# A change to a kernel

A Trainium2 kernel in Tile. Each change is traced through the code before it is run; then its result is given, and at the end why.

## The reference

~~~python
import numpy as np
import jax
import jax.numpy as jnp
def _softmax(x, axis=-1):
    return jax.nn.softmax(x, axis=axis)
def _gelu(x):
    return jax.nn.gelu(x, approximate=True)
def _silu(x):
    return jax.nn.silu(x)
def _sigmoid(x):
    return jax.nn.sigmoid(x)
def _layernorm(x, axis=-1, eps=1e-05):
    m = jnp.mean(x, axis=axis, keepdims=True)
    v = jnp.var(x, axis=axis, keepdims=True)
    return (x - m) / jnp.sqrt(v + eps)
def _scatter_add(tgt, idx, src, axis=0):
    return tgt.at[idx].add(src)
def _segment_sum(src, seg, n):
    return jax.ops.segment_sum(src, seg, n)
kernel_name = 'mk_flamingo_gated_d1_seqx_r4_7792cc'
def setup_inputs(seed: int=0):
    np.random.seed(seed)
    _w = jnp.asarray
    def _rec_inputs():
        import jax
        import jax.numpy as jnp
        _rk = jax.random.key(seed)
        x = -0.0003929 + 0.9999 * jax.random.normal(jax.random.fold_in(_rk, 1), (16, 128, 1024), jnp.float32)
        _lenS = 128 - jax.random.randint(jax.random.fold_in(_rk, 7), (16,), 0, max(1, 128 // 4) + 1, jnp.int32)
        _lenS2 = 128 - jax.random.randint(jax.random.fold_in(_rk, 8), (16,), 0, max(1, 128 // 4) + 1, jnp.int32)
        _ctx_4096P = jax.random.normal(jax.random.fold_in(_rk, 11), (16, 16, 1024), jnp.float32)
        _ctx_4096c = jax.random.dirichlet(jax.random.fold_in(_rk, 511), 0.3 * jnp.ones((16,), jnp.float32), (16, 128))
        _ctx_4096t = jnp.einsum('bsk,bkd->bsd', _ctx_4096c, _ctx_4096P)
        _ctx_4096t = _ctx_4096t * jax.lax.rsqrt(jnp.mean(jnp.square(_ctx_4096t)) + 1e-12) * 0.953939
        ctx_4096 = 2.81802e-05 + 1.00001 * (_ctx_4096t + 0.3 * jax.random.normal(jax.random.fold_in(_rk, 611), (16, 128, 1024), jnp.float32))
        _g = jax.random.normal(jax.random.fold_in(_rk, 9001), (2, 1), jnp.float32)
        _g = jnp.sign(_g) * jnp.maximum(jnp.abs(_g), 1.0) + (_g == 0) * 1.0
        g_xattn = _g[0]
        g_ffn = _g[1]
        return (x, ctx_4096, g_xattn, g_ffn)
    x, ctx_4096, g_xattn, g_ffn = _rec_inputs()
    def _L0_xattn_setup():
        import jax, jax.numpy as jnp
        import numpy as np
        EMBED = 1024
        HEADS = 32
        GROUP = 4
        KV_HEADS = HEADS // GROUP
        HEAD_DIM = EMBED // HEADS
        B, S = (2, 512)
        key = jax.random.key(seed)
        ks = jax.random.split(key, 7)
        scale = 0.02
        return {'queries': jax.random.normal(ks[0], (B, S, EMBED), dtype=jnp.float32), 'keys': jax.random.normal(ks[1], (B, S, EMBED), dtype=jnp.float32), 'values': jax.random.normal(ks[2], (B, S, EMBED), dtype=jnp.float32), 'Wq': jax.random.normal(ks[3], (EMBED, EMBED), dtype=jnp.float32) * scale, 'Wk': jax.random.normal(ks[4], (EMBED, KV_HEADS * HEAD_DIM), dtype=jnp.float32) * scale, 'Wv': jax.random.normal(ks[5], (EMBED, KV_HEADS * HEAD_DIM), dtype=jnp.float32) * scale, 'Wo': jax.random.normal(ks[6], (EMBED, EMBED), dtype=jnp.float32) * scale}
    _L0_xattn_all = _L0_xattn_setup()
    _L0_xattn_in = {k: v for k, v in _L0_xattn_all.items() if k in ('Wq', 'Wk', 'Wv', 'Wo')}
    del _L0_xattn_all
    def _L0_ffn_setup():
        import jax, jax.numpy as jnp
        import numpy as np
        D = 1024
        F = 2752
        B, S = (4, 512)
        key = jax.random.key(seed)
        k_x, k_g, k_u, k_d = jax.random.split(key, 4)
        scale = 0.02
        return {'x': jax.random.normal(k_x, (B, S, D), dtype=jnp.float32), 'W_gate': jax.random.normal(k_g, (F, D), dtype=jnp.float32) * scale, 'W_up': jax.random.normal(k_u, (F, D), dtype=jnp.float32) * scale, 'W_down': jax.random.normal(k_d, (D, F), dtype=jnp.float32) * scale}
    _L0_ffn_all = _L0_ffn_setup()
    _L0_ffn_in = {k: v for k, v in _L0_ffn_all.items() if k in ('W_gate', 'W_up', 'W_down')}
    del _L0_ffn_all
    return {'x': x, 'ctx_4096': ctx_4096, 'g_xattn': g_xattn, 'g_ffn': g_ffn, 'L0_xattn_Wq': _L0_xattn_in['Wq'], 'L0_xattn_Wk': _L0_xattn_in['Wk'], 'L0_xattn_Wv': _L0_xattn_in['Wv'], 'L0_xattn_Wo': _L0_xattn_in['Wo'], 'L0_ffn_W_gate': _L0_ffn_in['W_gate'], 'L0_ffn_W_up': _L0_ffn_in['W_up'], 'L0_ffn_W_down': _L0_ffn_in['W_down']}
def reference(x, ctx_4096, g_xattn, g_ffn, L0_xattn_Wq, L0_xattn_Wk, L0_xattn_Wv, L0_xattn_Wo, L0_ffn_W_gate, L0_ffn_W_up, L0_ffn_W_down):
    import jax
    import jax.numpy as jnp
    def _L0_xattn_ref(queries, keys, values, Wq, Wk, Wv, Wo):
        import jax, jax.numpy as jnp
        import numpy as np
        EMBED = 1024
        HEADS = 32
        GROUP = 4
        KV_HEADS = HEADS // GROUP
        HEAD_DIM = EMBED // HEADS
        B, S = (2, 512)
        b, s, _ = queries.shape
        q = (queries @ Wq).reshape(b, s, KV_HEADS, GROUP, HEAD_DIM)
        k = (keys @ Wk).reshape(b, s, KV_HEADS, HEAD_DIM)
        v = (values @ Wv).reshape(b, s, KV_HEADS, HEAD_DIM)
        scale = 1.0 / jnp.sqrt(jnp.asarray(HEAD_DIM, dtype=q.dtype))
        scores = jnp.einsum('bqhgd,bkhd->bhgqk', q, k) * scale
        attn = jax.nn.softmax(scores, axis=-1)
        out = jnp.einsum('bhgqk,bkhd->bqhgd', attn, v)
        out = out.reshape(b, s, EMBED)
        return out @ Wo
    def _L0_ffn_ref(x, W_gate, W_up, W_down):
        import jax, jax.numpy as jnp
        import numpy as np
        D = 1024
        F = 2752
        B, S = (4, 512)
        out_shape = x.shape[:-1] + (W_down.shape[0],)
        xt = x.reshape(-1, x.shape[-1])
        up = xt @ W_up.T
        gate = jax.nn.silu(xt @ W_gate.T)
        y = gate * up @ W_down.T
        return y.reshape(out_shape)
    x = x + jnp.tanh(g_xattn[0]) * _L0_xattn_ref(_layernorm(x, axis=-1), ctx_4096, ctx_4096, L0_xattn_Wq, L0_xattn_Wk, L0_xattn_Wv, L0_xattn_Wo)
    x = x + jnp.tanh(g_ffn[0]) * _L0_ffn_ref(_layernorm(x, axis=-1), L0_ffn_W_gate, L0_ffn_W_up, L0_ffn_W_down)
    return x
_drawn_inputs = setup_inputs
def setup_inputs(seed=0):
    import zlib
    import numpy as np
    out = dict(_drawn_inputs(seed))
    spreads = {}
    factors = {}
    for name, (base, spread) in spreads.items():
        noise = np.random.default_rng([zlib.crc32(name.encode()), seed]).standard_normal(out[name].shape)
        drawn = base * np.exp(spread * noise) if base else spread * noise
        out[name] = jnp.asarray(drawn.astype(out[name].dtype))
    for name, factor in factors.items():
        out[name] = (out[name] * factor).astype(out[name].dtype)
    return out
~~~

## The kernel

This version passes the check below.

~~~python
import math
from contextlib import ExitStack
import concourse.bass as bass
import concourse.tile as tile
from concourse import bass_isa, mybir
from concourse._compat import with_exitstack
from concourse.bass import ts
from concourse.masks import make_identity
F32 = mybir.dt.float32
F32R = mybir.dt.float32r
AF = mybir.ActivationFunctionType
ALU = mybir.AluOpType
PSUM = bass.MemoryType.PSUM
DRAM = bass.MemoryType.DRAM
P = 128
NTOK = 2048
D = 1024
KT = D // P
FF = 2752
NFT = 22
KV = 8
G = 4
HD = 32
TB = 512
ONES = 16
VW = 2 * HD + ONES
NBLK = NTOK // TB
BPB = TB // P
EPS = 1e-5
SCALE = 1.0 / math.sqrt(HD)
KQ = KT // 2
NGRP = NTOK // (2 * TB)
CHUNKS = (range(0, 8), range(8, 16), range(16, 22))
BANK = {1: "x", 2: "y", 3: "z", 4: "x", 5: "z", 6: "x", 7: "x"}
ORDER = (1, 5, 6, 2, 7, 3, 4)
QUARTERS = ("m6", "m7", "m3", "m4")
MOST, REST, ALL = slice(0, TB // 2), slice(TB // 2, TB), slice(0, TB)
FIRST = ((1, ALL), (2, ALL), (6, MOST), (5, MOST), (7, MOST), (5, REST), (6, REST), (7, REST), (3, ALL), (4, ALL))
LEAD = 27
RATE = 1.08
@with_exitstack
def flamingo_kernel(ctx: ExitStack, tc: tile.TileContext, x, ctxt, gx, gf, wqkv, wo, wgu, wd, out):
    nc = tc.nc
    def pool(name, side=None, space=None):
        kw = {"name": name, "bufs": 1}
        if side:
            kw["side"] = side
        if space:
            kw["space"] = space
        return tc.tile_pool(**kw)
    cst = ctx.enter_context(pool("cst", "left"))
    dr = ctx.enter_context(pool("dr", None, DRAM))
    mA = ctx.enter_context(pool("mA", "right"))
    fx = ctx.enter_context(pool("fx", "right"))
    ident = cst.tile([P, P], F32, name="ident")
    make_identity(nc, ident)
    mhalf = cst.tile([P, 1], F32, name="mhalf")
    nc.gpsimd.memset(mhalf, -0.5)
    gate = cst.tile([P, 2], F32, name="gate")
    nc.scalar.dma_start(gate[:, 0:1], gx.partition_broadcast(P))
    nc.scalar.dma_start(gate[:, 1:2], gf.partition_broadcast(P))
    tg = cst.tile([P, 3], F32, name="tg")
    def gates():
        nc.scalar.activation(tg[:, 0:2], gate, AF.Tanh)
        nc.vector.tensor_scalar(tg[:, 2:3], tg[:, 1:2], -1.0, None, ALU.mult)
    qd, kd, vd = ([None] * NBLK for _ in range(3))
    for t in range(NBLK):
        qd[t] = dr.tile([KV // 2, 2, HD, 2 * G, TB], F32, name=f"qd{t}")
        kd[t] = dr.tile([3, HD, KV, TB], F32, name=f"kd{t}")
        vd[t] = dr.tile([TB, KV * VW], F32, name=f"vd{t}")
    od, rd, x1d = ([None] * (NTOK // P) for _ in range(3))
    for b in range(NTOK // P):
        od[b] = dr.tile([KV // 2, VW, 2, G, P], F32, name=f"od{b}")
        rd[b] = dr.tile([KV // 2, 2, G, P], F32, name=f"rd{b}")
        x1d[b] = dr.tile([P, D], F32, name=f"x1d{b}")
    hd = [[dr.tile([BPB, P, len(c), 2 * P], F32, name=f"hd{i}{g}") for g in range(NGRP)] for i, c in enumerate(CHUNKS)]
    def f32(a):
        return a.bitcast(F32)
    def split(h, l, src):
        nc.scalar.copy(h, src)
        nc.vector.tensor_tensor(l, src, f32(h), ALU.subtract)
    def mm3(ps, lh, ll, rh, rl, first, last):
        nc.tensor.matmul(ps, lh, rh, start=first, stop=False)
        nc.tensor.matmul(ps, lh, rl, start=False, stop=False)
        nc.tensor.matmul(ps, ll, rh, start=False, stop=last)
    def moments(st, i, half):
        if st is None:
            st = cst.tile([P, 2, 6], F32, name="bst", tag="bst", bufs=2)
        nc.vector.bn_stats(st[:, i, :], half)
        return st
    rs_ = cst.tile([P, NTOK // P], F32, name="rs_")
    nb_ = cst.tile([P, NTOK // P], F32, name="nb_")
    def layernorm(st, b):
        mv = cst.tile([P, 2], F32, name="mv", tag="mv", bufs=2)
        nc.vector.bn_aggr(mv, st)
        ve = cst.tile([P, 1], F32, name="ve", tag="ve", bufs=2)
        nc.vector.tensor_scalar(ve, mv[:, 1:2], EPS, None, ALU.add)
        nm = cst.tile([P, 1], F32, name="nm", tag="nm", bufs=2)
        nc.vector.tensor_scalar(nm, mv[:, 0:1], -1.0, None, ALU.mult)
        rs, nb = rs_[:, b : b + 1], nb_[:, b : b + 1]
        nc.gpsimd.tensor_tensor(rs, ve, mhalf, ALU.pow)
        nc.gpsimd.tensor_tensor(nb, nm, rs, ALU.mult)
        return rs, nb
    def projections(pp, early, ps_, quarters, hooks):
        seq = [(g, u) for g in range(NGRP) for u in (8, 9, 10, 11, *range(8))]
        ready, at, raws = [], [0], {}
        def room(g=1):
            if g == 0:
                return early.tile([P, D], F32, name="first", tag="first", bufs=8)
            return pp.tile([P, D], F32, name="raw4", tag="raw4", bufs=4)
        def bank():
            return ps_.tile([P, TB], F32, name="mm", tag="mm", bufs=4)
        def pieces(i):
            return (slice(0, D // 2), slice(D // 2, D)) if i == 0 else (slice(0, D),)
        def wload(i):
            if i < len(seq):
                raws[i] = room()
                for s in pieces(i):
                    nc.sync.dma_start(raws[i][:, s], wqkv[seq[i][1]][:, s])
        def wsplit():
            i = at[0]
            if i < len(seq):
                wh = pp.tile([P, D], F32R, name="wh", tag="wh", bufs=2)
                wl = pp.tile([P, D], F32R, name="wl", tag="wl", bufs=2)
                for s in pieces(i):
                    split(wh[:, s], wl[:, s], raws[i][:, s])
                raws.pop(i)
                ready.append((wh, wl))
                at[0] += 1
                if i >= 3:
                    wload(i + 1)
        ctx_, craws = {}, {}
        def ctx_load(g, i):
            if g < NGRP and i < 2 * KQ:
                a, k = divmod(i, KQ)
                craws[i] = room(g)
                nc.sync.dma_start(
                    craws[i].rearrange("p (k t) -> p k t", k=2),
                    ctxt[ts(k, 2 * P), ts(2 * g + a, TB)].rearrange("(k p) t -> p k t", p=P),
                )
        def ctx_split(g, i):
            if g < NGRP:
                a, k = divmod(i, KQ)
                if k % 2 == 0:
                    n = QUARTERS[2 * a + k // 2]
                    ctx_[g, a, k // 2] = mA.tile([P, 2, KQ, TB], F32R, name=n, tag=n)
                c = ctx_[g, a, k // 2]
                s = slice(2 * (k % 2), 2 * (k % 2) + 2)
                split(c[:, 0, s], c[:, 1, s], craws.pop(i).rearrange("p (k t) -> p k t", k=2))
        xs, xn = {}, {}
        def xn_room():
            e = [
                fx.tile([P, KQ, TB], F32R, name="raw", tag="raw", bufs=2),
                fx.tile([P, KQ, TB], F32R, name="raw", tag="raw", bufs=2),
                fx.tile([P, KQ, TB], F32R, name="sum", tag="sum"),
                fx.tile([P, KQ, TB], F32R, name="sta", tag="sta"),
            ]
            o = [pp.tile([P, KQ, TB], F32R, name=f"xn{i}", tag=f"xn{i}") for i in range(4)]
            return [[z[0:2], z[2:4]] for z in (e, o)]
        def x_load(b, g=0):
            xs[b] = room(g)
            nc.sync.dma_start(xs[b], x[ts(b, P), :])
        def stats(b):
            st = moments(None, 0, xs[b][:, :512])
            layernorm(moments(st, 1, xs[b][:, 512:]), b)
        def normed(b):
            nc.vector.tensor_scalar(xs[b], xs[b], rs_[:, b : b + 1], nb_[:, b : b + 1], ALU.mult, ALU.add)
        def transposed(b):
            x_ = xs.pop(b)
            hl = xn[b // (2 * BPB)][b // BPB % 2]
            for h in range(2):
                pt = bank().rearrange("p (i t) -> p i t", t=P)
                for i in range(4):
                    nc.tensor.transpose(pt[:, i, :], x_[:, ts(4 * h + i, P)], ident)
                split(hl[0][h][:, :, ts(b % BPB, P)], hl[1][h][:, :, ts(b % BPB, P)], pt)
        def evacuate(ps, *dst):
            e = pp.tile([P, 2, TB], F32R, name="e", tag="e", bufs=2)
            split(e[:, 0, :], e[:, 1, :], ps)
            for z in dst:
                src = f32(e[:, : z.shape[0]])
                nc.sync.dma_start(z.rearrange("s d h t -> (d h) s t"), src)
        vt = pp.tile([P, 2, KV, VW], F32R, name="vt")
        one = cst.tile([P, 1], F32, name="one")
        nc.gpsimd.memset(one, 1.0)
        for i in range(2):
            nc.gpsimd.tensor_copy(vt[:, i, :, HD : HD + ONES], one.unsqueeze(2).to_broadcast([P, KV, ONES]))
        def wo_load(i):
            z, k = i // 2, 2 * (i % 2)
            r = KQ * (z % 2) + k
            craws[i] = room()
            nc.sync.dma_start(
                craws[i].rearrange("p (k t) -> p k t", k=2), wo[r : r + 2, :, ts(z // 2, TB)].rearrange("k p d -> p k d")
            )
        def wo_split(i):
            z, k = i // 2, 2 * (i % 2)
            n = QUARTERS[z]
            if k == 0:
                quarters[n] = mA.tile([P, 2, KQ, TB], F32R, name=n, tag=n)
            m = quarters[n]
            split(m[:, 0, k : k + 2], m[:, 1, k : k + 2], craws.pop(i).rearrange("p (k t) -> p k t", k=2))
        todo = {}
        def at_step(g, q, *fns):
            todo.setdefault((g, q), []).extend(fns)
        def step(g, q):
            for fn in todo.pop((g, q), []):
                fn()
        n = 2 * BPB
        QS = 16
        T0 = (11, 12, 13, 14, 16, 17, 18, 19)
        for g in range(NGRP):
            for q in (0, 6, 8, 14, 16, 22, 24, 30, 32, 38, 40, 46):
                at_step(g, q, wsplit)
            for i in range(n):
                b = g * n + i
                if g == 0:
                    q = T0[i]
                    at_step(0, q - 1, lambda b=b: normed(b))
                    at_step(0, q, lambda b=b: transposed(b), lambda b=b: x_load(n + b))
                    at_step(0, QS + 3 + i, lambda b=b: (stats(n + b), xs.pop(n + b)))
                else:
                    q = 2 * i + 2
                    at_step(1, q - 2, lambda b=b: normed(b))
                    at_step(1, q, lambda b=b: transposed(b))
                    if i + 3 < n:
                        at_step(1, q, lambda b=b: x_load(b + 3, 1))
            if g == 0:
                at_step(0, 5, gates)
                for i in range(n):
                    at_step(0, T0[i] - 3, lambda i=i: stats(i))
                for i in range(n):
                    at_step(0, QS + 11 + 2 * i, lambda i=i: ctx_load(1, i))
                    at_step(0, QS + 14 + 2 * i if i < n - 1 else QS + 27, lambda i=i: ctx_split(1, i))
                for i in range(3):
                    at_step(0, QS + 29 + i, lambda b=n + i: x_load(b, 1))
            else:
                for i in range(n):
                    at_step(1, QS - 2 + 2 * i, lambda i=i: wo_load(i))
                    at_step(1, QS + 1 + 2 * i, lambda i=i: wo_split(i))
                for q, fns in hooks.items():
                    at_step(1, QS + q, *fns)
        wload(0)
        for i in range(KQ):
            ctx_load(0, i)
        wload(1)
        for i in range(KQ, n):
            ctx_load(0, i)
        wload(2)
        wload(3)
        wsplit()
        for i in range(KQ):
            ctx_split(0, i)
        for b in range(KQ):
            x_load(b)
        for i in range(KQ, n):
            at_step(0, i - KQ + 1, lambda i=i: ctx_split(0, i), lambda i=i: x_load(i))
        for g in range(NGRP):
            xn[g] = xn_room()
            q = 0
            wk = []
            for a in range(2):
                for f in range(2):
                    if a == 0:
                        wk.append(ready.pop(0))
                    wh, wl = wk[f]
                    ps = bank()
                    for k in range(KT):
                        if k % 4 == 0:
                            step(g, q)
                            q += 1
                        c = ctx_[g, a, k // 4]
                        mm3(
                            ps, wh[:, ts(k, P)], wl[:, ts(k, P)], c[:, 0, k % 4], c[:, 1, k % 4], k == 0, k == KT - 1
                        )
                        if k == 3:
                            yield
                    z = kd[2 * g + a][:, ts(f, HD // 2)]
                    evacuate(ps, z[1:3], z[0:1])
                    yield
            wv = []
            for a in range(2):
                acc = [bank() for _ in range(2)]
                acc = [acc[b // 2][:, ts(b % 2, 256)] for b in range(BPB)]
                for h in range(2):
                    if a == 0:
                        wv.append(ready.pop(0))
                    wh, wl = wv[h]
                    c = ctx_[g, a, h]
                    for b in range(BPB):
                        if b % 2 == 0:
                            step(g, q)
                            q += 1
                        for k in range(KQ):
                            s = ts(k, 256)
                            mm3(
                                acc[b], c[:, 0, k, ts(b, P)], c[:, 1, k, ts(b, P)], wh[:, s], wl[:, s],
                                h == k == b % 2 == 0, h == 1 and k == KQ - 1 and b % 2 == 1,
                            )
                        if b % 2:
                            if h == 1:
                                for i in range(2):
                                    pv = acc[b - 1 + i].rearrange("p (h d) -> p h d", d=HD)
                                    split(vt[:, i, :, HD + ONES :], vt[:, i, :, :HD], pv)
                                nc.sync.dma_start(
                                    vd[2 * g + a][ts(b // 2, 2 * P), :].rearrange("(i p) c -> p i c", p=P),
                                    f32(vt).rearrange("p i h d -> p i (h d)"),
                                )
                            yield
            use = {}
            order = [(f + d, a) for f in (0, 2, 4, 6) for a in range(2) for d in range(2)]
            for f, a in order:
                if f not in use:
                    use[f] = ready.pop(0)
                wh, wl = use[f]
                xh, xl = xn[g][a]
                ps = bank()
                for k in range(KT):
                    h, kk = divmod(k, 4)
                    if kk == 0:
                        step(g, q)
                        q += 1
                    mm3(ps, wh[:, ts(k, P)], wl[:, ts(k, P)], xh[h][:, kk], xl[h][:, kk], k == 0, k == KT - 1)
                    if k == 3:
                        yield
                evacuate(ps, qd[2 * g + a][f // 2, :, ts(f % 2, HD // 2)])
                yield
    def attention(ap, ps_, cells, gap, lags, npr, nq, nb):
        units = [(m, j) for m in range(len(cells)) for j in range(2)]
        ks, vs, qs, ss, pr, mx, ph, pl, po = ({} for _ in range(9))
        done = {}
        later = {}
        def load_k(m):
            if m < len(cells):
                t, c, b = cells[m]
                bt = ts(b, P)
                ks[m] = ap.tile([96, 2, P], F32R, name="ks", tag="ks", bufs=2)
                h = slice(2 * c, 2 * c + 2)
                nc.sync.dma_start(f32(ks[m]), kd[t].rearrange("s d h t -> (s d) h t")[:, h, bt])
        def load_v(m):
            if m < len(cells):
                t, c, b = cells[m]
                vs[m] = ap.tile([P, 2, VW], F32R, name="vta", tag="vta", bufs=2)
                nc.sync.dma_start(
                    f32(vs[m]).rearrange("p h d -> p (h d)"), vd[t][ts(b, P), 2 * c * VW : (2 * c + 2) * VW]
                )
        def load_q(m):
            if m < len(cells):
                t, c, b = cells[m]
                qs[m] = ap.tile([96, 2 * G, P], F32R, name="qs", tag="qs", bufs=nq)
                src = qd[t][c, :, :, :, ts(b, P)]
                nc.sync.dma_start(f32(qs[m][: 2 * HD]), src.rearrange("s d h t -> (s d) h t"))
                nc.sync.dma_start(f32(qs[m][2 * HD :]), src[0])
        def scores(n):
            m, j = units[n]
            ss[n] = ps_.tile([P, TB], F32, name="sc", tag="sc", bufs=nb)
            nc.tensor.matmul(ss[n], ks[m][:, j, :], qs[m][:, ts(j, G)], start=True, stop=True)
            if j == 1:
                ks.pop(m)
                load_k(m + 2)
                qs.pop(m)
                load_q(m + nq)
        def take(n):
            pr[n] = ap.tile([P, TB], F32, name="pr", tag="pr", bufs=npr)
            nc.scalar.copy(pr[n], ss.pop(n))
            mx[n] = ap.tile([P, TB], F32, name="mx", tag="mx")
            nc.gpsimd.partition_all_reduce(mx[n], pr[n], P, bass_isa.ReduceOp.max)
        def shift(n):
            nc.vector.tensor_tensor(pr[n], pr[n], mx.pop(n), ALU.subtract)
        def expo(n):
            nc.scalar.activation(pr[n], pr[n], AF.Exp, scale=SCALE)
            ph[n] = ap.tile([P, TB], F32R, name="ph", tag="ph", bufs=2)
            nc.scalar.copy(ph[n], pr[n])
        def rest(n):
            pl[n] = ap.tile([P, TB], F32R, name="pl", tag="pl", bufs=2)
            nc.vector.tensor_tensor(pl[n], pr.pop(n), f32(ph[n]), ALU.subtract)
        def gather(n):
            m, j = units[n]
            po[n] = ps_.tile([P, TB], F32, name="av", tag="av", bufs=nb)
            nc.tensor.matmul(po[n][:VW], vs[m][:, j, :], ph.pop(n), start=True, stop=False)
            nc.tensor.matmul(po[n][:VW], vs[m][:, j, :], pl.pop(n), start=False, stop=True)
            if j == 1:
                vs.pop(m)
                load_v(m + 2)
        def leave(n, i):
            m, j = units[n]
            t, c, b = cells[m]
            os_ = ap.tile([VW, G, P], F32, name="os", tag="os", bufs=nb)
            copy = nc.vector.tensor_copy if gap == 1 and n % 2 else nc.scalar.copy
            copy(os_.rearrange("p g t -> p (g t)"), po.pop(n)[:VW])
            bb, k = t * BPB + b, 2 * c + j
            nc.sync.dma_start(od[bb][k % 4, :, k // 4], os_)
            done[bb] = done.get(bb, 0) + 1
            if done[bb] == KV:
                rc = ap.tile([P, 32], F32, name="rc", tag="rc", bufs=2)
                def fetch():
                    nc.sync.dma_start(rc, od[bb][:, HD].rearrange("k z g (r x) -> k (z g r) x", x=32))
                def invert():
                    nc.vector.reciprocal(rc, rc)
                    nc.sync.dma_start(rd[bb].rearrange("k z g (r x) -> (k z g r) x", x=32), rc)
                later.setdefault(i + gap, []).append(fetch)
                later.setdefault(i + 4 * gap, []).append(invert)
        for m in range(2):
            load_k(m)
            load_q(m)
        for m in range(2):
            load_v(m)
        for m in range(2, nq):
            load_q(m)
        for _ in range(4):
            yield
        n_units = len(units)
        steps = dict(zip((scores, take, shift, expo, rest, gather, leave), lags))
        order = (gather, scores, take, shift, expo, rest, leave) if gap == 1 else (rest, shift, scores, take, gather, leave, expo)
        last = (n_units - 1) * gap + max(lags)
        i = 0
        while i <= last or later:
            for fn in later.pop(i, []):
                fn()
            for fn in order:
                n = i - steps[fn]
                if n >= 0 and n % gap == 0 and n // gap < n_units:
                    n //= gap
                    if fn is leave:
                        leave(n, i)
                    else:
                        fn(n)
            yield
            i += 1
    fp = mB = psB = None
    def stile(i):
        n = "abc"[i]
        return (fx if i == 0 else fp).tile([P, 2, 2, KQ, P], F32R, name=f"st{n}", tag=f"st{n}")
    class Outer:
        def __init__(self, g):
            self.g = g
            self.raw, self.rr, self.o, self.xr, self.st = ({} for _ in range(5))
        def load(self, i):
            if i >= 2 * BPB:
                return
            b = self.g * 2 * BPB + i
            raw = fx.tile([P, 2, KV, P], F32, name="raw", tag="raw", bufs=2)
            for i_, d in enumerate((slice(HD + ONES, VW), slice(0, HD))):
                src = od[b][:, d].rearrange("k d z g t -> k d (z g t)")
                nc.sync.dma_start(raw[:, i_].rearrange("p h t -> p (h t)"), src)
            rr = fx.tile([P, 2, KV, P], F32, name="sum", tag="sum")[:, 0]
            row = rd[b].rearrange("k z g t -> k (z g t)").unsqueeze(1).to_broadcast([KV // 2, HD, KV * P])
            nc.sync.dma_start(rr.rearrange("p h t -> p (h t)"), row)
            self.raw[i], self.rr[i] = raw, rr
        def rows(self, i):
            if i >= 2 * BPB:
                return
            b = self.g * 2 * BPB + i
            self.xr[i] = []
            for j in range(2):
                c = fp.tile([P, TB], F32, name="c", tag="c", bufs=5)
                nc.sync.dma_start(c, x[ts(b, P), ts(j, TB)])
                self.xr[i].append(c)
        def norm(self, i):
            raw = self.raw[i]
            nc.vector.tensor_tensor(raw[:, 0], raw[:, 0], raw[:, 1], ALU.add)
            nc.vector.tensor_tensor(raw[:, 0], raw[:, 0], self.rr.pop(i), ALU.mult)
        def part(self, i):
            raw = self.raw.pop(i)
            o = stile((i + 1) % 3 if i else 0)
            split(o[:, 0].rearrange("p h k t -> p (h k) t"), o[:, 1].rearrange("p h k t -> p (h k) t"), raw[:, 0])
            self.o[i] = o
        def product(self, i, cb, j, before=(None, None)):
            o = self.o[i]
            ps = psB.tile([P, TB], F32, name=f"b{'xz'[j]}", tag=f"b{'xz'[j]}", bufs=2)
            for h in range(2):
                if before[h]:
                    before[h]()
                w = cb[QUARTERS[2 * j + h]]
                for k in range(KQ):
                    mm3(ps, o[:, 0, h, k], o[:, 1, h, k], w[:, 0, k], w[:, 1, k], h == k == 0, h == 1 and k == KQ - 1)
            s = self.xr[i][j]
            nc.vector.scalar_tensor_tensor(s, ps, tg[:, 0:1], s, ALU.mult, ALU.add)
            b = self.g * 2 * BPB + i
            nc.sync.dma_start(x1d[b][:, ts(j, TB)], s)
            self.st[i] = moments(self.st.get(i), j, s)
        def second(self, i, meanwhile=None):
            rs, nb = layernorm(self.st.pop(i), self.g * 2 * BPB + i)
            z = fp.tile([P, 2, TB], F32, name="std", tag="std")
            if meanwhile:
                meanwhile()
            for j in range(2):
                nc.scalar.activation(z[:, j], self.xr[i][j], AF.Identity, bias=nb, scale=rs)
            self.xr[i] = z
        def transposed(self, i, mq):
            z = self.xr.pop(i)
            for q in range(2):
                pt = psB.tile([P, 4, P], F32, name=f"b{'yz'[q]}", tag=f"b{'yz'[q]}", bufs=2)
                for k in range(4):
                    nc.tensor.transpose(pt[:, k, :], z[:, q, ts(k, P)], ident)
                nc.scalar.copy(mq[q, i // BPB][:, :, ts(i % BPB, P)], pt)
    def still(raw, n, eng):
        sb = {}
        a = [[raw[:, i, j] for j in range(2)] for i in range(2)]
        s_ = fx.tile([P, 4, KQ, P], F32, name="sum", tag="sum")
        s1, s2, s3, s4 = (s_[:, i, :n] for i in (1, 0, 2, 3))
        sub, tt = ALU.subtract, eng.tensor_tensor
        def pair(i, names, src):
            k = len(names)
            c = stile(i) if i < 3 else fp.tile([P, 2, 1, KQ, P], F32R, name="std", tag="std")
            split(c[:, 0, :k, :n], c[:, 1, :k, :n], src)
            for i, name in enumerate(names):
                sb[name] = c[:, :, i]
        def first():
            tt(s1, a[1][0], a[1][1], sub)
            tt(s2, s1, a[0][0], sub)
            pair(0, (1, 2), raw[:, 0])
        def second():
            tt(s3, a[0][0], a[1][0], sub)
            tt(s4, a[0][1], s2, ALU.add)
            pair(1, (6, 5), s_[:, 0:2, :n])
        def third():
            pair(2, (7, 3), s_[:, 2:4, :n])
        def fourth():
            pair(3, (4,), raw[:, 1, 1:2])
        return sb, [first, second, third, fourth]
    def product(ps, st, mv, n, start, cols):
        for k in range(n):
            lh, ll, rh, rl = st[:, 0, k], st[:, 1, k], mv[:, 0, k, cols], mv[:, 1, k, cols]
            for i, (l_, r_) in enumerate(((lh, rh), (lh, rl), (ll, rh))):
                nc.tensor.matmul(
                    ps, l_, r_, start=start and k == i == 0, stop=k == n - 1 and i == 2, skip_group_check=not start
                )
    def mtile(name):
        return (mA if name in QUARTERS else mB).tile([P, 2, KQ, TB], F32R, name=name, tag=name)
    class Gated:
        def __init__(self, g, f):
            self.g, self.f, self.n = g, f, KQ
            self.after, self.before = {}, []
        def load(self):
            self.raw = fx.tile([P, 2, 2, KQ, P], F32, name="raw", tag="raw", bufs=2)
            nc.sync.dma_start(self.raw.rearrange("p m h k f -> p m (h k f)"), wgu[self.f].rearrange("m p c -> p m c"))
        def sums(self):
            busy = self.g == 0 or self.f < 2
            return still(self.raw, KQ, nc.vector if busy else nc.gpsimd)
        def begin(self):
            self.c = {}
        def room(self, i):
            self.c[i] = fp.tile([P, TB], F32, name="c", tag="c", bufs=5)
            return self.c[i]
        def store(self, src, half):
            c, i = next((c, self.f - r[0]) for c, r in enumerate(CHUNKS) if self.f in r)
            dst = hd[c][self.g][2 * half : 2 * half + 2, :, i].rearrange("b p t -> p b t")
            nc.sync.dma_start(dst, src.rearrange("p (b t) -> p b t", b=2))
        def done(self, p, ps, cols):
            c = self.c
            tt = nc.vector.tensor_tensor
            if p in (1, 5, 6):
                i = {1: 1, 5: 3, 6: 2}[p]
                if cols in (ALL, MOST):
                    self.room(i)
                nc.scalar.copy(c[i][:, cols], ps)
            elif p == 2:
                tt(c[1], ps, c[1], ALU.add)
            elif p == 7:
                tt(c[3][:, cols], c[3][:, cols], ps, ALU.subtract)
            elif p == 3:
                tt(c[2], ps, c[2], ALU.subtract)
                nc.scalar.activation(c[1], c[1], AF.Silu)
                nc.scalar.activation(c[2], c[2], AF.Silu)
                tt(c[2], c[2], c[3], ALU.mult)
                self.store(c[2], 1)
            else:
                tt(c[1], ps, c[1], ALU.mult)
                self.store(c[1], 0)
    class Down:
        PLACE = {1: (0, 0), 2: (0, 0), 5: (1, 1), 6: (0, 1), 7: (1, 1), 3: (0, 1), 4: (1, 0)}
        FIRST, LAST = (1, 5, 6, 4), (2, 7, 3, 4)
        MINUS = (6, 7)
        def __init__(self, c, p):
            self.c, self.p, self.n = c, p, len(CHUNKS[c]) // 2
            self.after, self.before = {}, []
            self.y = {}
        def load(self):
            self.raw = fx.tile([P, 2 * self.n, 2 * P], F32, name="raw", tag="raw", bufs=2)
            nc.sync.dma_start(self.raw, hd[self.c][self.p // BPB][self.p % BPB])
        def sums(self):
            near = self.p < 2
            return still(
                self.raw.rearrange("p (h k) (m t) -> p m h k t", h=2, m=2), self.n, nc.vector if near else nc.gpsimd
            )
        def row(self, p):
            m, j = self.PLACE[p]
            return 2 * self.p + m, ts(j, TB)
        def fetch(self, p):
            b, cols = self.row(p)
            self.y[self.PLACE[p]] = y = fp.tile([P, TB], F32, name="c", tag="c", bufs=5)
            nc.scalar.dma_start(y, x1d[b][:, cols])
        def begin(self):
            pass
        def done(self, p, ps, _):
            y = self.y[self.PLACE[p]]
            g = tg[:, 2:3] if p in self.MINUS else tg[:, 1:2]
            nc.vector.scalar_tensor_tensor(y, ps, g, y, ALU.mult, ALU.add)
            if p in self.LAST:
                b, cols = self.row(p)
                nc.sync.dma_start(out[ts(b, P), cols] if self.c == len(CHUNKS) - 1 else x1d[b][:, cols], y)
    def run(units, cb, ready, steps):
        fetches = [(u, p) for u in units for p in ORDER if isinstance(u, Down) and p in Down.FIRST]
        slot = {(id(u), p): 7 * i + k for i, u in enumerate(units) for k, p in enumerate(ORDER)}
        for i, u in enumerate(units):
            for fn in u.before:
                fn()
            sb, own = ready, steps
            nxt = units[i + 1] if i + 1 < len(units) else None
            ready, steps = nxt.sums() if nxt else (None, [])
            if i + 2 < len(units):
                units[i + 2].load()
            u.begin()
            bank = {}
            for k, (p, cols) in enumerate(FIRST if i == 0 else [(p, ALL) for p in ORDER]):
                z = BANK[p]
                while fetches and slot[id(fetches[0][0]), fetches[0][1]] <= 7 * i + k + 2:
                    v, q = fetches.pop(0)
                    v.fetch(q)
                fresh = z not in bank
                if fresh:
                    bank[z] = psB.tile([P, TB], F32, name=f"b{z}", tag=f"b{z}", bufs=2)
                product(bank[z][:, cols], sb[p], cb[f"m{p}"], u.n, fresh, cols)
                u.done(p, bank[z][:, cols], cols)
                for fn in u.after.get(k if i == 0 else p, []):
                    fn()
                if own:
                    own.pop(0)()
                elif k in ((4, 7, 8, 9) if i == 0 else (3, 4, 5, 6)) and steps:
                    steps.pop(0)()
                yield
        run.left = ready, steps
    def casts(cb, n):
        def cast(name, src, k=slice(0, KQ), cols=slice(0, TB)):
            if name not in cb or cb[name] is None:
                cb[name] = mtile(name)
            c = cb[name]
            kk = slice(k.start, min(k.stop, n))
            split(c[:, 0, kk, cols], c[:, 1, kk, cols], src[:, kk, cols])
        return cast
    def quarter(mq, i, dtype=F32):
        n = f"q{i // 2}{i % 2}"
        return mq.tile([P, KQ, TB], dtype, name=n, tag=n)
    def premake(units, mq, n, src, made):
        a = []
        def start():
            a.append(quarter(mq, 0))
            nc.sync.dma_start(a[0][:, :n], src(0, 0))
        def add(h, j):
            nc.gpsimd.dma_start(a[0][:, :n], src(h, j), accum_op=ALU.add)
        def keep(name, i, j):
            h, l = quarter(mq, i, F32R), quarter(mq, j, F32R)
            split(h[:, :n], l[:, :n], a[0][:, :n])
            made[name] = dr.tile([P, 2, n, TB], F32, name=name + "d", tag=f"{name}d{made['c']}")
            for k, z in enumerate((h, l)):
                nc.sync.dma_start(made[name][:, k], f32(z[:, :n]))
        units[0].before.append(start)
        units[1].before.append(lambda: add(0, 1))
        units[2].before.append(lambda: add(1, 1))
        units[3].after[1] = [lambda: keep("m6", 1, 2)]
        units[4].before.append(lambda: add(1, 0))
        units[5].after[1] = [lambda: keep("m4", 3, 1)]
    def swap(cb, units, mq, n, src, made):
        q = {}
        def load(i, h, j):
            q[i] = quarter(mq, i)
            nc.sync.dma_start(q[i][:, :n], src(h, j))
        def prefetch():
            load(0, 0, 0)
            load(1, 0, 0)
            load(2, 1, 0)
            load(3, 0, 1)
        def add():
            nc.gpsimd.dma_start(q[1][:, :n], src(0, 1), accum_op=ALU.add)
            nc.gpsimd.dma_start(q[3][:, :n], src(1, 1), accum_op=ALU.add)
        def make(name, i):
            cb[name] = None
            casts(cb, n)(name, q[i])
        def bring(name):
            m = cb[name] = mtile(name)
            nc.sync.dma_start(f32(m[:, :, :n]), made[name])
        units[-3].before.append(prefetch)
        units[-2].before.append(add)
        u = units[-1]
        u.after[1] = [lambda: (make("m1", 0), load(0, 1, 1))]
        u.after[5] = [lambda: make("m5", 1)]
        u.after[6] = [lambda: bring("m6")]
        u.after[2] = [lambda: make("m2", 2)]
        u.after[7] = [lambda: make("m7", 3)]
        u.after[3] = [lambda: make("m3", 0)]
        u.after[4] = [lambda: bring("m4")]
    def outer(g, cb, mq, o, units):
        cast = casts(cb, KQ)
        n = 2 * BPB
        q = {}
        def sums(i):
            cols = slice((i % BPB) * P, (i % BPB + 1) * P)
            if i < BPB:
                cast("m1", q[0, 0], cols=cols)
                cast("m2", q[1, 0], cols=cols)
                return
            a, b, c, d = (q[h, j][:, :, cols] for h, j in ((0, 0), (1, 0), (0, 1), (1, 1)))
            add(a, c)
            if i == n - 1:
                cast("m5", q[0, 0], cols=REST)
            add(c, d)
            if i < n - 2:
                cast("m5", q[0, 0], cols=cols)
                add(a, d)
                add(b, a)
        def add(x_, y):
            nc.vector.tensor_tensor(x_, x_, y, ALU.add)
        four = {"m6": (0, 0), "m7": (0, 1), "m3": (1, 1), "m4": (1, 0)}
        def late(name, cols):
            if cols is not REST:
                cb[name] = None
            cast(name, q[four[name]], cols=cols)
        def last(h, j):
            return q[h, j][:, :, REST]
        o.norm(1)
        o.part(1)
        o.load(2)
        for i in range(n):
            if i + 1 < n:
                o.rows(i + 1)
            if i == n - 2:
                ready, steps = units[0].sums()
            if i >= n - 2:
                steps.pop(0)()
            o.product(i, cb, 0)
            if i == 0:
                pool_ = mq()
                for h in range(2):
                    for j in range(2):
                        q[h, j] = pool_.tile([P, KQ, TB], F32, name=f"q{h}{j}", tag=f"q{h}{j}")
                o.product(i, cb, 1)
            elif i < n - 1:
                o.product(i, cb, 1, (None, lambda: o.transposed(i - 1, q)))
            else:
                o.product(i, cb, 1, (lambda: late("m6", MOST), lambda: o.transposed(i - 1, q)))
            if i < n - 1:
                o.second(i)
                if i + 2 < n:
                    o.norm(i + 2)
                    o.part(i + 2)
                if i:
                    sums(i - 1)
                if i + 3 < n:
                    o.load(i + 3)
                else:
                    units[i + 3 - n].load()
            else:
                o.second(i, lambda: (sums(i - 1), late("m7", MOST)))
        after = units[0].after
        after[1] = [lambda: (o.transposed(n - 1, q), sums(n - 1))]
        after[3] = [lambda: (add(last(0, 0), last(1, 1)), late("m6", REST))]
        after[4] = [lambda: (late("m7", REST), add(last(1, 0), last(0, 0)))]
        after[5] = [lambda: late("m3", ALL)]
        after[6] = [lambda: late("m4", ALL)]
        yield from run(units, cb, ready, steps)
    with ExitStack() as body:
        body.enter_context(tc.manual_schedule())
        cb = {}
        o = Outer(0)
        hooks = {
            26: [lambda: o.load(0)],
            29: [lambda: o.norm(0), lambda: o.part(0), lambda: o.load(1)],
        }
        with pool("pp", "right") as pp, pool("psP", None, PSUM) as psP:
            pairs = [(t, b) for t in range(2) for b in range(BPB)]
            cells = [(t, c, b) for c in range(2) for t, b in pairs] + [(t, c, b) for t, b in pairs for c in range(2, 4)]
            with pool("early", "left") as early:
                host = projections(pp, early, psP, cb, hooks)
                for _ in range(LEAD):
                    next(host)
            with pool("att", "left") as att:
                follow = attention(att, psP, cells, 1, (0, 1, 2, 3, 4, 5, 5), 4, 2, 2)
                due = 0
                for _ in host:
                    due += RATE
                    while due >= 1:
                        next(follow, None)
                        due -= 1
                for _ in follow:
                    pass
        mB = body.enter_context(pool("mB", "right"))
        fp = body.enter_context(pool("fp", "right"))
        psB = body.enter_context(pool("psB", None, PSUM))
        groups = [[Gated(g, f) for f in range(NFT)] for g in range(NGRP)]
        downs = [[Down(c, p) for p in range(NTOK // (2 * P))] for c in range(len(CHUNKS))]
        tail = groups[1] + sum(downs, [])
        for a, b in zip(tail, tail[1:]):
            a.follow = b
        with pool("mq", "left") as mq:
            o.rows(0)
            host = outer(0, cb, lambda: mq, o, groups[0])
            for _ in range(7):
                next(host)
        o = Outer(1)
        with pool("att", "left") as att, pool("psC", None, PSUM) as psC:
            cells = [(t, c, b) for t in (2, 3) for b in range(BPB) for c in range(KV // 2)]
            follow = attention(att, psC, cells, 2, (0, 0, 1, 2, 3, 5, 5), 4, 2, 1)
            for _ in range(len(FIRST) + 7 * (NFT - 3) + 3 - 7):
                next(follow, None)
                next(host)
            for _ in follow:
                pass
        mq = body.enter_context(pool("mq", "left"))
        w = {}
        def fill(z):
            w[z] = quarter(mq, z)
            src = wo[KQ * (z % 2) : KQ * (z % 2) + KQ, :, ts(z // 2, TB)]
            nc.sync.dma_start(w[z], src.rearrange("k p d -> p k d"))
        def turn(z):
            cb[QUARTERS[z]] = None
            casts(cb, KQ)(QUARTERS[z], w[z])
        for z in range(4):
            fill(z)
        u = groups[0][-1]
        u.before.append(lambda: (o.rows(0), o.load(0)))
        u.after[5] = [lambda: o.norm(0)]
        u.after[6] = [lambda: turn(0)]
        u.after[2] = [lambda: (o.part(0), o.load(1))]
        u.after[7] = [lambda: turn(1)]
        u.after[3] = [lambda: turn(2)]
        u.after[4] = [lambda: turn(3)]
        for _ in host:
            pass
        for name in ("m1", "m2", "m5"):
            cb[name] = None
        def part(c):
            def src(h, j):
                n = len(CHUNKS[c]) // 2
                r = CHUNKS[c][0] * P + h * n * P
                return wd[r : r + n * P, ts(j, TB)].rearrange("(k p) d -> p k d", p=P)
            return src
        before = (groups[1], *downs)
        for c in range(len(CHUNKS)):
            n, made = len(CHUNKS[c]) // 2, {"c": c}
            premake(groups[1][1 + 6 * c :], mq, n, part(c), made)
            swap(cb, before[c], mq, n, part(c), made)
        for _ in outer(1, cb, lambda: mq, o, tail):
            pass
def kernel(**inputs):
    import numpy as np
    import concourse.bacc as bacc
    from concourse.bass_utils import run_bass_kernel_spmd as run
    c = np.ascontiguousarray
    w = {k[3:]: np.asarray(v) for k, v in inputs.items() if k.startswith("L0_")}
    def units(a):
        return c(a.reshape(KT, P, -1, P).transpose(2, 1, 0, 3).reshape(-1, P, D))
    def heads(a):
        return c(a.reshape(D, -1, 8, HD).transpose(0, 1, 3, 2).reshape(D, -1))
    def padded(a):
        return np.concatenate([a, np.zeros((NFT * P - FF, D), np.float32)])
    gu = np.stack([units(c(padded(w[k]).T)) for k in ("ffn_W_gate", "ffn_W_up")], axis=1)
    wv = w["xattn_Wv"].reshape(2, 4, P, 256).transpose(0, 2, 1, 3).reshape(2, P, D)
    arrays = {
        "in_x": c(np.asarray(inputs["x"]).reshape(NTOK, D)),
        "in_ctxt": c(np.asarray(inputs["ctx_4096"]).reshape(NTOK, D).T),
        "in_gx": c(np.asarray(inputs["g_xattn"]).reshape(1)),
        "in_gf": c(np.asarray(inputs["g_ffn"]).reshape(1)),
        "in_wqkv": np.concatenate([units(heads(w["xattn_Wq"])), units(heads(w["xattn_Wk"])), wv]),
        "in_wo": c(w["xattn_Wo"].reshape(2, KV // 2, G, HD, D).transpose(0, 2, 1, 3, 4).reshape(KV, P, D)),
        "in_wgu": gu,
        "in_wd": padded(c(w["ffn_W_down"].T)),
    }
    nc = bacc.Bacc("TRN2", target_bir_lowering=False, num_devices=1)
    args = [nc.dram_tensor(k, a.shape, mybir.dt.from_np(a.dtype), kind="ExternalInput").ap() for k, a in arrays.items()]
    args.append(nc.dram_tensor("out_x", (NTOK, D), F32, kind="ExternalOutput").ap())
    with tile.TileContext(nc, schedule_with_timeline_sim=True) as tc:
        flamingo_kernel(tc, *args)
    r = run(nc, [arrays], core_ids=[0])
    return r.results[0]["out_x"].reshape(16, P, D)
~~~

## The check

Each version is built for the chip and then run in the instruction-level simulator with its race detector on. The run must end, and the outputs must be finite and agree with the reference within bounds. A version can fail by a data race, a semaphore race, a deadlock, NaN or inf, wrong values, a read of memory that it has not written, or a refusal by the build. The simulator fills memory that was never written with NaN and refuses most reads of bytes that still belong to an earlier tile. Tile gives a tile its slot at its first write; tiles of one tag take their slots in the order in which the code first writes them, while other ready work may be reordered; a deadlock over slots is found when the kernel is built.

## Change 1, to the kernel above

~~~diff
--- before.py
+++ after.py
@@ -173,12 +173,17 @@
                 for i in range(4):
                     nc.tensor.transpose(pt[:, i, :], x_[:, ts(4 * h + i, P)], ident)
                 split(hl[0][h][:, :, ts(b % BPB, P)], hl[1][h][:, :, ts(b % BPB, P)], pt)
+        stores = []
+        def flush():
+            while stores:
+                stores.pop(0)()
         def evacuate(ps, *dst):
             e = pp.tile([P, 2, TB], F32R, name="e", tag="e", bufs=2)
             split(e[:, 0, :], e[:, 1, :], ps)
-            for z in dst:
-                src = f32(e[:, : z.shape[0]])
-                nc.sync.dma_start(z.rearrange("s d h t -> (d h) s t"), src)
+            def store():
+                for z in dst:
+                    nc.sync.dma_start(z.rearrange("s d h t -> (d h) s t"), f32(e[:, : z.shape[0]]))
+            stores.append(store)
         vt = pp.tile([P, 2, KV, VW], F32R, name="vt")
         one = cst.tile([P, 1], F32, name="one")
         nc.gpsimd.memset(one, 1.0)
@@ -204,6 +209,7 @@
         def step(g, q):
             for fn in todo.pop((g, q), []):
                 fn()
+            flush()
         n = 2 * BPB
         QS = 16
         T0 = (11, 12, 13, 14, 16, 17, 18, 19)
@@ -300,10 +306,9 @@
                                 for i in range(2):
                                     pv = acc[b - 1 + i].rearrange("p (h d) -> p h d", d=HD)
                                     split(vt[:, i, :, HD + ONES :], vt[:, i, :, :HD], pv)
-                                nc.sync.dma_start(
-                                    vd[2 * g + a][ts(b // 2, 2 * P), :].rearrange("(i p) c -> p i c", p=P),
-                                    f32(vt).rearrange("p i h d -> p i (h d)"),
-                                )
+                                dst = vd[2 * g + a][ts(b // 2, 2 * P), :].rearrange("(i p) c -> p i c", p=P)
+                                src = f32(vt).rearrange("p i h d -> p i (h d)")
+                                stores.append(lambda dst=dst, src=src: nc.sync.dma_start(dst, src))
                             yield
             use = {}
             order = [(f + d, a) for f in (0, 2, 4, 6) for a in range(2) for d in range(2)]
@@ -323,6 +328,7 @@
                         yield
                 evacuate(ps, qd[2 * g + a][f // 2, :, ts(f % 2, HD // 2)])
                 yield
+        flush()
     def attention(ap, ps_, cells, gap, lags, npr, nq, nb):
         units = [(m, j) for m in range(len(cells)) for j in range(2)]
         ks, vs, qs, ss, pr, mx, ph, pl, po = ({} for _ in range(9))
@@ -387,7 +393,7 @@
             copy = nc.vector.tensor_copy if gap == 1 and n % 2 else nc.scalar.copy
             copy(os_.rearrange("p g t -> p (g t)"), po.pop(n)[:VW])
             bb, k = t * BPB + b, 2 * c + j
-            nc.sync.dma_start(od[bb][k % 4, :, k // 4], os_)
+            later.setdefault(i + 1, []).append(lambda: nc.sync.dma_start(od[bb][k % 4, :, k // 4], os_))
             done[bb] = done.get(bb, 0) + 1
             if done[bb] == KV:
                 rc = ap.tile([P, 32], F32, name="rc", tag="rc", bufs=2)
@@ -395,9 +401,10 @@
                     nc.sync.dma_start(rc, od[bb][:, HD].rearrange("k z g (r x) -> k (z g r) x", x=32))
                 def invert():
                     nc.vector.reciprocal(rc, rc)
+                def keep():
                     nc.sync.dma_start(rd[bb].rearrange("k z g (r x) -> (k z g r) x", x=32), rc)
-                later.setdefault(i + gap, []).append(fetch)
-                later.setdefault(i + 4 * gap, []).append(invert)
+                for k_, fn in enumerate((fetch, invert, keep)):
+                    later.setdefault(i + 3 + 3 * k_ if gap == 1 else i + 2 + 2 * k_, []).append(fn)
         for m in range(2):
             load_k(m)
             load_q(m)
~~~

### Trace

1. The diff, hunk by hunk.
 - `evacuate`: the split into `e` (pool `pp`, tag "e", bufs=2) stays. The DMAs to `kd`/`qd` become a closure in `stores`.
 - `step`: calls `flush()` after its `todo` functions.
 - V phase: the DMA from `vt` (one tile) to `vd` is queued, with `dst` and `src` bound as defaults.
 - End of `projections`: `flush()` at the depth of `for g`.
 - `leave`: the `os_` to `od[bb]` DMA moves to `later[i + 1]` (tag "os", bufs=nb).
 - `fetch`, `invert` and a new `keep`: `i+3, i+6, i+9` for gap 1; `i+2, i+4, i+6` for gap 2 (tag "rc", bufs=2, and DRAM `rd`).

2. Closures. `store` binds `e` and `dst` of its own `evacuate` call, and `z` is its own loop variable. The lambda in `leave` uses `bb`, `k`, `os_`, locals of that call; the later loop rebinds `k_` and `fn`, not `k`. Each closure therefore names the tile and block of its own call.

3. Can `e` be rewritten before its store is issued? A K or Q unit calls `step` at k=0 and k=4 and evacuates after k=7. Unit u's store goes out in unit u+1's first step, and the slot returns at unit u+2. At most one evacuation is pending. From g=0 to g=1, step (1, 0) flushes it. After g=1's last evacuation and yield, the host resumes once more, reaches `flush()` and stops; `for _ in host` performs that resumption, and `pp` is still open. Closed by those lines.

4. `vt` has one tile. With h=1, b=1 writes it and queues; b=2 calls `step` and flushes; b=3 writes again; the following step (next `a` at b=0, or Q unit 0) flushes. Each store precedes the next split in the code, so Tile orders the write behind the read.

5. Does attention read `qd`, `kd` or `vd` before the delayed store is in the code? One group gives 8 K yields, 8 V yields and 32 Q yields. Q unit u yields at 17+2u and 18+2u. LEAD=27 stops in unit 5 at k=3, where units 0 to 4 are flushed. The next host trip reaches yield 28 with unit 5 pending, and attention starts. It loads cells (0,0,0) and (0,0,1), needing `qd[0][0]` from units 0 and 1, plus `kd[0]` and `vd[0]`. All are stored.

6. A middle trip: unit 5 writes `qd[0][1]`, first read by cell 8. `load_q(8)` runs at i=13, call 18, after 17 host trips, yield 44. Cell 16 needs `qd[0][2]` (units 8, 9, flushed by yield 37) and loads at call 34, yield 59. Cell 17 needs `qd[0][3]` (units 12, 13, flushed by 45) and loads at yield 61. The margin is many yields. Groups t=2,3 are read only after `host` has ended and flushed.

7. `os`, gap 1, bufs=2: leave at i, store at the start of i+1 because `later.pop` runs before the order loop. Gap 2, bufs=1: leave at i, store at i+1, next leave at i+2. The last leave at `last` leaves an entry in `later`, and `while i <= last or later` keeps running. No store is lost.

8. The `od` read. The final leave for a block at i stores at i+1; `fetch` is at i+3 or i+2, after all eight stores. `invert` follows `fetch` and `keep` follows `invert`, all with tracked dependencies on `rc`.

9. `rc` slots, gap 1: in the last 16 cells a block finishes every 4 steps. First writes fall at 3, 7, 11 relative to the first finish, and the first `keep` at 9. The third `rc` is created by `tile()` at 8, before that `keep`; is that a slot deadlock? The slot is taken at the first write, at 11, after 9. Gap 2 finishes blocks 16 steps apart.

10. `Outer(0).load(0)` is called by the host at step (1, 42), between yields 90 and 91, after floor(63*1.08)=68 calls, so i up to 63 is in the code. Block 0 ends at n=35, leave i=40, `keep` i=49. Written. `load(1)` runs at step 45 before yield 94: 71 calls, i=66; block 1 has leave 44 and `keep` 53. Written. Later loads come after the attention loop.

11. Can the sync queue form a cycle at step 42? `load(0)` takes a "raw" slot held by `xn[1]` a=0, which Q unit 13 (f=7, a=0) still reads in this very unit. So that DMA waits for matmuls later in the code, and now unit 12's store and the `os` store of i=63 are queued behind it. Unit 13's `e` slot is unit 11's, stored at step 40, and its matmuls do not need `e`. At yield 91 exactly one attention call runs, i=64 (64*1.08=69.12). Its `gather(59)` needs `ph`/`pl` of 59 from i≤63, `vta` loaded at i=60, and the bank freed by `leave(57)` at i=62. That copy needed the `os` slot of `leave(55)`, stored at i=61. `leave(59)` at i=64 reuses the slot of i=62, stored at i=63, ahead of `load(0)`. `scores(64)` does not exist. PE therefore reaches k=4..7 and unit 13 ends; the queue opens already after its k=3, since the "raw" and "sum" slots that `load(0)` takes are last read at k=0..3. No cycle.

12. Other forward waits: `units[2].load()` behind `fourth` lies in the first seven yields of `outer`, with no attention beside it. In the gap 2 region, `still`'s four steps finish inside the previous unit, so `raw` is free at each load. `keep` of the last block is i=137 and `for _ in follow` drains it before `o.load(0)` of group 1.

13. Legality and space: every moved instruction is the same operation on the same engine; no tile or size is new. Completion order rests on Tile's semaphores, as the Trainium skill's DMA page demands, since one queue does not order two DMAs.

14. Weighing: no step found a read ahead of its write or a lost store, and the slots held by a later release in steps 11 and 12 close no cycle. The riskiest new access is the `os`/unit 12 store behind `load(0)` at step 42, closed in step 11. The forecast is that the version passes.

Verdict before the run: it passes the check (chance of passing: 91 in 100).

### Result

The version passed the check.

## Why change 1 passed

A near version produced NaN or inf:

~~~text
NonfiniteError: qd3_86 has 32768 nan elements, 50%
~~~

From that version to this one:

~~~diff
--- before.py
+++ after.py
@@ -329,4 +329,5 @@
                 evacuate(ps, qd[2 * g + a][f // 2, :, ts(f % 2, HD // 2)])
                 yield
+        flush()
     def attention(ap, ps_, cells, gap, lags, npr, nq, nb):
         units = [(m, j) for m in range(len(cells)) for j in range(2)]
~~~

`evacuate` no longer issues its DMA; it appends `store`, and the next `step` issues it through `flush()`. Every unit but the last has a following step. The last Q unit is (f, a) = (7, 1) of g=1. It evacuates after its second and final step, so only the `flush()` after the `for g` loop can issue its store. `for _ in host` resumes the generator after its last yield and so reaches that call.

The near version lacks exactly that line. Its lost store is the one to `qd[3][3, :, 16:32]`, since `ts(f % 2, HD // 2)` with f=7 picks the upper 16 rows. `load_q` for a cell with t=3, c=3 reads `qd[t][c, :, :, :, ts(b, P)]`, which is 2·32·8·128 = 65536 elements. The missing half is 2·16·8·128 = 32768, which matches "qd3_86 has 32768 nan elements, 50%". The message names the tensor; the particular store is derived from the code.

The rule comes from the code and the checker: a deferred instruction exists only if its closure is called, and DRAM never written holds NaN. Tile cannot order a store that was never traced.

Within the loops, each `e` and `vt` store is flushed before its slot's next write, and each `os_` store is traced at `i + 1`, ahead of `fetch` at `i + 3` or `i + 2`.

The trace in hindsight. The forecast was right. Step 3 decided it: after the last evacuation the host "resumes once more, reaches `flush()` and stops". The near run confirms that nothing else issues that store.

The recounted figures hold: 48 yields per group, 68 calls and i=63 at step (1, 42), one call (i=64) at yield 91, and the last `keep` at i=137. 

The pass settles, for the simulator, the doubts in steps 9, 11 and 12 about `rc` slots and stores queued behind `load(0)`. How a chip orders these was not run; the code leaves it to Tile's semaphores.

To carry over. When stores are deferred into a list drained by a later step, find the last producer and check that a drain follows it, that a generator is resumed far enough to reach it, and that each drain is traced before the first read and before the source slot is rewritten.
